# A change to a kernel

A Trainium2 kernel in raw Bass. Each change is traced through the code before it is run; then its result is given, and at the end why.

## The inputs

The reference program's inputs, by name, type and shape:

~~~text
x: float32 [4, 256, 256]
ctx_1024: float32 [4, 4096, 256]
L0_xattn_Wq: float32 [256, 256]
L0_xattn_bq: float32 [256]
L0_xattn_Wk: float32 [256, 256]
L0_xattn_bk: float32 [256]
L0_xattn_Wv: float32 [256, 256]
L0_xattn_bv: float32 [256]
L0_xattn_Wh: float32 [256, 256]
L0_xattn_bh: float32 [256]
L0_attn_Wqkv: float32 [256, 768]
L0_attn_bqkv: float32 [768]
L0_attn_Wout: float32 [256, 256]
L0_attn_bout: float32 [256]
L0_attn_omega: float32 [2, 16, 16, 32]
L0_attn_quad_nodes: float32 [2]
L0_attn_quad_weights: float32 [2]
L0_ffn_w_gate: int32 [768, 256]
L0_ffn_w_up: int32 [768, 256]
L0_ffn_w_down: int32 [256, 768]
~~~

## The kernel

This version passes the check below. Parts that the changes do not touch are left out, as marked.

~~~python
import concourse.bass as bass
from concourse import mybir
from contextlib import ExitStack
FP32 = mybir.dt.float32
FP32R = mybir.dt.float32r
BF16 = mybir.dt.bfloat16
INT32 = mybir.dt.int32
ALU = mybir.AluOpType
ACT = mybir.ActivationFunctionType
AX = mybir.AxisListType
B, S, D = 4, 256, 256
T = 4096
H = 16
DH = D // H
P = 128
CI = D // P
ST = S // P
CH = 512
NCH = T // CH
TT = CH // P
GH = 4
G = H // GH
STEPS = TT * G
PAIRS = TT // 2
QUAD = 2 * 2
M, R = 32, 2
F = R * M
HID = 768
HB = HID // P
EPS = 1e-5
QUANT = 1.0 / 127.0
KEY_PART = (0, 0, 1)
QUERY_PART = (0, 1, 0)
SLOTS = len(KEY_PART)
HALF = H // CI
ROWS = P // 2
SHIFT = 2 * HALF
LAG = 2
NPROB = 4
AHEAD = 5
BANKS_ALONE = 4
SAMPLE = 64
DEN_LEAST, DEN_MOST = 2.0 ** -40, 2.0 ** 40
VALUE_SLOTS = {3: 0, 5: 1}
KEY_SLOTS = {9: 0, 13: 1}
SPLIT_SLOT = 15
SETUP_PASS = 5
UNITS = {0: ("k", 0, 0), 1: ("k", 0, 1), 4: ("k", 1, 0), 5: ("k", 1, 1),
         8: ("v", 0, 0), 10: ("v", 1, 0), 12: ("v", 2, 0), 13: ("v", 3, 0)}
VECTOR_ONLY = ("ln0", "kbd", "qcopy", "qcopy0", "fullmax", "o", "ss0", "ss1", "norm0", "norm1",
               *(f"gate{k}" for k in range(HB)))
HEAD = ["ln0", "ln0T", "q", "kbd", "max0", "max1", "max2", "max3", "maxT"]
HEAD_GENERAL = ["ln0", "ln0T", "q", "qcopy0", "fullmax", "maxT", "qcopy"]
LINEAR = ["feat1", "A0", "A1", "feat2", "A2", "A3", "pv0", "feat3", "A4", "A5", "feat4", "A6", "A7", "pv1", "feat5",
          "A8", "A9", "feat6", "A10", "A11", "pv2", "feat7", "A12", "A13", "A14", "A15", "pv3"]
LINEAR_AT = [QUAD * quad + place for quad in range(10, 22)
             for place in ((2, 3) if quad % QUAD == 0 else (0, 1, 2) if quad % QUAD == 3 else (0, 1))]
AT = {"o": 1, "oT0": 3, "oT1": 4, "yT": 19, "wh": 20, "ln1T": 24, "qk0": 25, "ss0": 25, "qk1": 26, "ss1": 26, "v": 28,
      "norm0": 34, "qkT0": 35, "norm1": 36, "qkT1": 36, "feat0": 37, **dict(zip(LINEAR, LINEAR_AT)),
      "o2T0": 88, "o2T1": 89, "y2T": 92, "wout": 93, "ln2T": 98, "gu0": 99, "gate0": 100, "gu1": 101, "gate1": 104,
      "gu2": 105, "gate2": 108, "gu3": 109, "gate3": 114, "gu4": 115, "gate4": 116, "gu5": 117, "gate5": 120,
      "down": 121}
TAIL = list(AT)
HEAD_AT = {"ln0": 94, "ln0T": 102, "q": 106, "kbd": 110, "max0": 112, "max1": 114, "max2": 116, "max3": 118,
           "maxT": 122}
WARM = {"yT": 18, "ln1T": 10, "qkT0": 15, "qkT1": 11, "y2T": 3, "ln2T": 10, "gu0": 3, "down": 5}
NORMALISED = TAIL.index("oT1") + 1
FEATS = [f"feat{p}" for p in range(H // 2)]
GATES = [f"gu{k}" for k in range(HB)]
ACT_BEHIND = {**{n: 1 - AT[n] % 2 for n in FEATS}, **{n: 1 - AT[n] % 2 for n in GATES}}
NEEDS = {"maxT": "max3", "oT0": "o", "oT1": "o", "qk1": "ln1T", "v": "ln1T", "qkT0": "norm0", "qkT1": "norm1",
# ... lines 72 to 75 left out
class Signals(dict):
    NAMES = ("ctx_in", "ctx_split",
# ... lines 78 to 87 left out
    def __init__(self, sem, prefix, head):
        for name in self.NAMES:
            self[name] = sem(prefix + name)
        self["k_stacked"] = [sem(prefix + "k_stacked0"), sem(prefix + "k_stacked1")]
        self.stages = {
            "product": ([n for n in head if n not in VECTOR_ONLY], [n for n in TAIL if n not in VECTOR_ONLY]),
            "operand": (head, TAIL),
            "powered": (["ln0"], ["wh", "norm0", "norm1", "wout"]),
            "acted": ([], FEATS + GATES), "kfeat": ([], [f"A{h}" for h in range(H)]),
        }
    def at(self, kind, clock, name):
        heads, tails, is_tail = clock
        per_head, per_tail = self.stages[kind]
        total = (per_tail if is_tail else per_head).index(name) + 1
        if per_head:
            total = heads * len(per_head) + total
        if per_tail:
            total = tails * len(per_tail) + total
        return total
    def bank(self, clock, name):
        return self.stages["product"][clock[2]].index(name)
    def ready(self, clock, name, banks):
        stages, products = self.stages["operand"][clock[2]], self.stages["product"][clock[2]]
        i, k = stages.index(name), products.index(name)
        need = NEEDS.get(name)
        i = stages.index(need) if need in stages else i - 1
        if k >= banks:
            i = max(i, stages.index(products[k - banks]))
        return self.at("operand", clock, stages[i])
class Interleaved(Signals):
    def __init__(self, sem, prefix):
        super().__init__(sem, prefix, HEAD)
        self.order = [(0, n) for n in HEAD]
        for b in range(B):
            self.order += [(tail, n) for step in range(BS) for tail, n in stages_of(b, step)]
        self.order += [(B - 1, n) for n in TAIL]
        self.rank = {}
        for kind, (per_head, per_tail) in self.stages.items():
            members = [s for s in self.order if s[1] in per_head or s[1] in per_tail]
            self.rank[kind] = {s: i + 1 for i, s in enumerate(members)}
    def at(self, kind, clock, name):
        return self.rank[kind][(clock[1] if clock[2] else clock[0], name)]
    def ready(self, clock, name, banks):
        batch = clock[1] if clock[2] else clock[0]
        mine = TAIL if clock[2] else HEAD
        need = NEEDS.get(name) or mine[mine.index(name) - 1]
        least = self.rank["operand"][(batch, need)]
        products = [s for s in self.order if s in self.rank["product"]]
        k = products.index((batch, name))
        if banks == 1 and k:
            least = max(least, self.rank["operand"][products[k - 1]])
        elif self.bank(clock, name) >= banks:
            least = max(least, self.rank["operand"][products[k - banks]])
        return least
BS = NCH * STEPS
STACKED = 16 * SLOTS * CI
Q_STACKED = 16 * SLOTS * CI
def stages_of(b, step):
    tails = [(b - 1, n) for n in TAIL if b and AT[n] == step]
    heads = [(b + 1, n) for n in HEAD if b + 1 < B and HEAD_AT[n] == step]
    return tails + heads
def perceiver(nc, x, ctxT, wqT, bq, wkT, bk, wvT, bv, whT, bh, wqkv, bqkv, wout, bout,
              omega, nodes, weights, wgT, wuT, wdT, out):
    ctx = ExitStack()
    with ctx:
        def sb(name, shape, dt=FP32):
            return ctx.enter_context(nc.sbuf_tensor(name, shape, dt))
        def sem(name):
            return ctx.enter_context(nc.semaphore(name))
        def scratch(name, shape, dt):
            return nc.dram_tensor(name, shape, dt, kind="Internal").ap()
# ... lines 159 to 163 left out
        wq_sb, wh_sb, wout_sb = sb("wq_sb", [P, CI, D]), sb("wh_sb", [P, CI, D]), sb("wout_sb", [P, CI, D])
        wqkv_sb = sb("wqkv_sb", [P, CI, 3 * D])
# ... lines 166 to 172 left out
        bqkv_sb = sb("bqkv_sb", [P, 3 * D])
        node, weight = sb("node", [P, 1]), sb("weight", [P, 1])
        node_neg, clip_most, clip_least = sb("node_neg", [P, 1]), sb("clip_most", [P, 1]), sb("clip_least", [P, 1])
        node_amp = sb("node_amp", [P, R])
        half_mask = sb("half_mask", [P, 2])
        head_mask = sb("head_mask", [P, H // 2])
        half_power, root_power = sb("half_power", [P, ST, 2 * H]), sb("root_power", [P, R])
        ident = sb("ident", [P, P])
        ident_heads = sb("ident_heads", [P, DH, HALF])[:, :, :]
        causal = sb("causal", [P, 3 * P])
        ctx_raw = sb("ctx_raw", [P, CI, CH])
        ctx_hi = [sb(f"ctx_hi{i}", [P, CI, CH], FP32R) for i in range(2)]
        ctx_lo = [sb(f"ctx_lo{i}", [P, CI, CH], FP32R) for i in range(2)]
# ... lines 186 to 198 left out
        xs, xn = sb("xs", [P, ST, D]), sb("xn", [P, ST, D])
# ... lines 200 to 202 left out
        veps, rstd = sb("veps", [P, ST]), sb("rstd", [P, ST])
# ... lines 204 to 209 left out
        ss, rnorm = sb("ss", [P, ST, 2 * H]), sb("rnorm", [P, ST, 2 * H])
# ... lines 211 to 217 left out
        hid = flat_amat.rearrange("p (k s) -> p k s", s=S)
        x_parts = [sb("x_hi", [P, CI, S], FP32R)[:, :, :], sb("x_lo", [P, CI, S], FP32R)[:, :, :]]
        gate_e, up = kfeat[:, 0, :, :], kfeat[:, 1, :, :]
        wstage = feat[:, :, :, :].rearrange("p a b c -> p (a b c)")
        wq_rows = kfeat[:, :, :, :].rearrange("p a b c -> p (a b c)")[:, 0:CI * D]
        ps_s = [ctx.enter_context(nc.psum_tensor(f"ps_s{i}", [P, 1024], FP32)) for i in range(2)]
        ps_o = ctx.enter_context(nc.psum_tensor("ps_o", [P, 1024], FP32))
        ps_p = ctx.enter_context(nc.psum_tensor("ps_p", [P, 512], FP32))
        ps_a = ctx.enter_context(nc.psum_tensor("ps_a", [P, 512], FP32))
        wk_in, wq_in, wv_in, b_in, late_in, om_in, i_in, w_ready = (
            sem(n) for n in ("wk_in", "wq_in", "wv_in", "b_in", "late_in", "om_in", "i_in", "w_ready"))
# ... lines 229 to 232 left out
        fast = Interleaved(sem, "f_")
        general = Signals(sem, "g_", HEAD_GENERAL)
        block = ctx.enter_context(nc.Block())
        def looped_passes(eng, body, p0=0):
            body(p0, 0, p0 // 2, True, False)
            with eng.Fori(0, NCH // 2 - 1) as c:
                body(c * 2 + (p0 + 1), 1, c + p0 // 2, False, False)
                body(c * 2 + (p0 + 2), 0, c + (p0 // 2 + 1), False, False)
            body(p0 + NCH - 1, 1, p0 // 2 + NCH // 2 - 1, False, True)
        def bank_of(c, name, clock, alone):
            if not alone or name == "down":
                return ps_a
            k = c.bank(clock, name) % BANKS_ALONE
            return ps_s[k // 2][:, k % 2 * 512:(k % 2 + 1) * 512]
        def head_of(b):
            return (b, b - 1, False)
        def tail_of(b):
            return (b + 2, b, True)
        def stages_at(b, step):
            return [(n, tail_of(of) if n in TAIL else head_of(of)) for of, n in stages_of(b, step)]
        def head_of_step(g, j):
            return j // CI * HALF + CI * g + j % CI
        def head_general(b):
            return (b, b, False)
        def tail_general(b):
            return (b + 1, b, True)
        def wr(a):
            return a.rearrange("(i p) n -> p i n", p=P)
        @block.sync
        def _(sp):
            def reg(value):
                return value if isinstance(value, int) else sp.to_reg(value)
            def address(value):
                return value if isinstance(value, int) else sp.snap(value)
            def wait_all(*pairs):
                pairs = [(s, reg(v)) for s, v in pairs]
                for s, v in pairs:
                    sp.wait_ge(s, v)
            def load_ctx(c, ppb, q):
                b, t0 = address((q // ppb) % B), address((q % NCH) * CH)
                if not (isinstance(q, int) and q == 0):
                    wait_all((c["ctx_split"], q))
                src = ctxT.rearrange("b (i p) t -> p b i t", p=P)
                sp.dma_start(ctx_raw[:, :, :],
                             src[:, bass.ds(b, 1), :, bass.ds(t0, CH)].rearrange("p b i t -> p (b i) t")
                             ).then_inc(c["ctx_in"], 16)
            def write_keys(c, q, par):
                for j in range(CI):
                    wait_all((c["k_out"], q * 2 + (j + (2 if c is general else 1))))
                    sp.dma_start(kscr[par][:, j, :, :].rearrange("i p t -> p i t"),
                                 kparts[:, :, j, :].bitcast(FP32)).then_inc(c["k_written"], 16)
            def stack_keys(c, q, par, used=None):
                wait_all((c["k_written"], q * 32 + 32), *([used] if used else []))
                for j in range(CI):
                    for n in range(SLOTS):
                        row = j * ROWS + SHIFT + n * DH
                        sp.dma_start(kstack[par][row:row + DH, :, :].bitcast(FP32),
                                     kscr[par][KEY_PART[n], j].rearrange("(d h) t -> d h t", d=DH)
                                     ).then_inc(c["k_stacked"][par], 16)
            def load_x(c, b, *waits):
                b = address(b)
                wait_all(*waits)
                sp.dma_start(xs[:, :, :],
                             x[bass.ds(b, 1), :, :].rearrange("b (i p) d -> p (b i) d", p=P)).then_inc(c["x_in"], 16)
            def load_head(c, b, *waits):
                b = address(b)
                wait_all(*waits)
                sp.dma_start(xh[:, :, :],
                             x[bass.ds(b, 1), :, :].rearrange("b (i p) d -> p (b i) d", p=P)).then_inc(c["h_in"], 16)
            def write_queries(c, clock):
                wait_all((c["operand"], c.at("operand", clock, "q")))
                sp.dma_start(qscr.rearrange("i j p s -> p (i j) s"),
                             qparts[:, :, :, :].rearrange("p i j s -> p (i j) s").bitcast(FP32)
                             ).then_inc(c["q_written"], 16)
            def stack_queries(c, heads, into):
                wait_all((c["q_written"], heads * 16 + 16))
                for j in range(CI):
                    for n in range(SLOTS):
                        row = j * ROWS + SHIFT + n * DH
                        sp.dma_start(into[row:row + DH, :, :].bitcast(FP32),
                                     qscr[QUERY_PART[n], j].rearrange("(d h) s -> d h s", d=DH)
                                     ).then_inc(c["q_stacked"], 16)
            def write_output(c, clock):
                wait_all((c["operand"], c.at("operand", clock, "oT1")))
                for t in range(ST):
                    sp.dma_start(oscr[:, t * P:(t + 1) * P, :].rearrange("h s d -> s h d"),
                                 y[:, t, :].rearrange("p (h d) -> p h d", h=H)).then_inc(c["o_written"], 16)
            def regroup_output(c, tails):
                wait_all((c["o_written"], tails * 32 + 32))
                sp.dma_start(y[:, :, :], oscr.rearrange("(t a) (u s) d -> (a u) t (s d)", t=ST, u=S // DH)
                             ).then_inc(c["o_in"], 16)
            def store(c, clock, b):
                b = address(b)
                wait_all((c["operand"], c.at("operand", clock, "down")))
                sp.dma_start(out[bass.ds(b, 1), :, :].rearrange("b (i p) d -> p (b i) d", p=P),
                             y[:, :, :]).then_inc(c["stored"], 16)
            sp.dma_start(wstage[:, 0:CI * D].rearrange("p (i n) -> p i n", i=CI), wr(wkT)).then_inc(wk_in, 16)
            load_ctx(fast, NCH, 0)
            load_head(fast, 0)
            sp.dma_start(b_rows[:, 0:CI], bq).then_inc(b_in, 16)
            sp.dma_start(b_rows[:, CI:2 * CI], bk).then_inc(b_in, 16)
            for t in range(2):
                sp.dma_start(bv_pair[:, t * H:(t + 1) * H, :].rearrange("p h d -> p (h d)"),
                             bv.partition_broadcast(P)).then_inc(b_in, 16)
            sp.dma_start(wq_rows.rearrange("p (i n) -> p i n", i=CI), wr(wqT)).then_inc(wq_in, 16)
            sp.dma_start(wstage[:, CI * D:2 * CI * D].rearrange("p (i n) -> p i n", i=CI), wr(wvT)).then_inc(wv_in, 16)
            load_ctx(fast, NCH, 1)
            write_keys(fast, 0, 0)
            write_queries(fast, head_of(0))
            stack_keys(fast, 0, 0)
            stack_queries(fast, 0, qstacks[0])
            load_ctx(fast, NCH, 2)
            write_keys(fast, 1, 1)
            for b in range(B):
                for p in range(NCH):
                    q = b * NCH + p
                    if p == 0 and b:
                        load_x(fast, b - 1,
                               *([(fast["operand"], fast.at("operand", tail_of(b - 2), "down"))] if b > 1 else []))
                        write_output(fast, tail_of(b - 1))
                    if q + 1 < B * NCH:
                        stack_keys(fast, q + 1, 1 - p % 2, (fast["scores"], q * STEPS) if q else None)
                    if p == 0 and b:
                        regroup_output(fast, b - 1)
                    if q + 3 < B * NCH:
                        load_ctx(fast, NCH, q + 3)
                    if p == 1 and b + 1 < B:
                        load_head(fast, b + 1, (fast["product"], fast.at("product", head_of(b), "ln0T")))
                    if q + 2 < B * NCH:
# ... lines 362 to 374 left out
            with sp.If(sp.value_load(verdict_int[0:1, 0:1]) < 1):
# ... lines 376 to 406 left out
                sp.wait_ge(c["stored"], B * 16 + 16)
                sp.wait_ge(c["k_stacked"][0], (B * NCH + 1) * STACKED)
                sp.wait_ge(c["k_stacked"][1], (B * NCH) * STACKED)
                sp.wait_ge(c["ctx_in"], (2 * B * NCH + 2) * 16)
        @block.tensor
        def _(pe):
# ... lines 413 to 429 left out
            def project_keys(q, j):
                pe.wait_ge(fast["ctx_split"], q + 1)
                if j:
                    pe.wait_ge(fast["k_out"], q * 2 + 1)
                elif q:
                    pe.wait_ge(fast["v_ready"], q * PAIRS)
                for part in range(CI):
                    project(fast, ("k", j, part), q, q % 2)
# ... lines 438 to 451 left out
            def project_free(c, unit, q, vt):
                kind, j, part = unit
                if kind == "k" and part == 0:
                    pe.wait_ge(c["k_out"], q * 2 + (j + 1))
                    if j == 0:
                        pe.wait_ge(c["ctx_split"], q + 1)
                        pe.wait_ge(c["v_ready"], vt + 1)
                elif kind == "v":
                    pe.wait_ge(c["v_ready"], vt + (j + 1))
                    if j == 0:
                        pe.wait_ge(c["k_out"], q * 2 + 3)
            def transpose_blocks(bank, src):
                for i in range(CI):
                    for s in range(ST):
                        last = nc.tensor.transpose(bank[:, i * S + s * P:i * S + (s + 1) * P],
                                                   src[:, s, i * P:(i + 1) * P], ident[:, :])
                return last
            def rows(bank, w, n, col=0):
                for t in range(ST):
                    for k in range(CI):
                        last = mm(bank[:, t * n:(t + 1) * n], xT[:, k, t * P:(t + 1) * P], w[:, k, col:col + n],
                                  start=k == 0, stop=k == CI - 1)
                return last
# ... lines 475 to 546 left out
            def down_part(c, k, bank, clock=None):
                if clock is not None:
                    pe.wait_ge(c["operand"], c.at("operand", clock, f"gate{k}"))
                for t in range(ST):
                    last = mm(bank[:, t * D:(t + 1) * D], hid[:, k, t * P:(t + 1) * P], wd_sb[:, k, :],
                              start=k + t == 0, stop=k == HB - 1, skip_group_check=True)
                return last
            def warm(bank, count):
                for _ in range(count):
                    mm(bank[:, 0:P], ident[:, :], ident[:, :], start=True, stop=True)
            def products(c, names, clock, alone=False):
                for name in names:
                    if alone and c is fast:
                        warm(ps_o, WARM.get(name, 0))
                    if alone and name[:4] == "gate" and name != "gate0":
                        down_part(c, int(name[4:]) - 1, ps_a, clock)
                    if name not in VECTOR_ONLY:
                        stage(c, name, clock, alone)
# ... lines 565 to 578 left out
            def score(c, s, par, queries):
                i, g = s // G, s % G
                for j in (0, 2, 1, 3):
                    half, u = divmod(head_of_step(g, j), HALF)
                    rows = slice(half * ROWS, (half + 1) * ROWS)
                    last = mm(ps_s[s % 2][:, j * S:(j + 1) * S],
                              kstack[par][rows, u, i * P:(i + 1) * P], queries[rows, u, :], start=True, stop=True)
                last.then_inc(c["scores"], 1)
# ... lines 587 to 603 left out
            def fast_scores(b, q, s):
                n = q * STEPS + s
                if n >= LAG:
                    pe.wait_ge(fast["exp_done"], n - LAG + 1)
                score(fast, s, q % 2, qstacks[b % 2])
            def fast_values(n):
                b, q, s = n // BS, n // STEPS, n % STEPS
                if b and n % BS == 0:
                    pe.wait_ge(fast["operand"], fast.at("operand", tail_of(b - 1), "o"))
                value_product(fast, n, s, q % 2, q % NCH == 0, q % NCH == NCH - 1, q * TT + s // G)
            def fast_slot(b, p, s):
                q = b * NCH + p
                if s in VALUE_SLOTS and q + 1 < B * NCH:
                    project_values(q + 1, VALUE_SLOTS[s])
                if s in KEY_SLOTS and q + 2 < B * NCH:
                    project_keys(q + 2, KEY_SLOTS[s])
                for name, clock in stages_at(b, p * STEPS + s):
                    products(fast, [name], clock)
# ... lines 622 to 641 left out
            for b in range(B):
                for p in range(NCH):
                    q = b * NCH + p
                    if p == 0:
                        pe.wait_ge(fast["q_stacked"], (b + 1) * Q_STACKED)
                        pe.wait_ge(fast["operand"], fast.at("operand", head_of(b), "maxT"))
                    if p == 0 and b == 1:
                        pe.wait_ge(late_in, 16 * 15)
                        pe.wait_ge(w_ready, 1)
                    pe.wait_ge(fast["k_stacked"][p % 2], (q // 2 + 1) * STACKED)
                    for s in range(0, STEPS, QUAD):
                        n = q * STEPS + s
# ... lines 654 to 673 left out
            with pe.If(pe.value_load(verdict_int[0:1, 0:1]) < 1):
# ... lines 675 to 681 left out
                with pe.Fori(0, B) as b:
                    products(c, ["ln0T", "q"], head_general(b))
                    def maximum_pass(p, par, half, first, last_chunk):
                        pe.wait_ge(c["k_stacked"][par], (b * NCH + half) * STACKED + STACKED)
                        if first:
                            pe.wait_ge(c["operand"], c.at("operand", head_general(b), "qcopy0"))
                        q, n0 = b * (2 * NCH) + p, b * BS + p * STEPS
                        for s in range(STEPS):
# ... lines 690 to 704 left out
                    def general_attend(p, par, half, first, last_chunk):
                        attend_pass(c, b, b * (2 * NCH) + p, b * BS + (p - NCH) * STEPS,
                                    b * (NCH * TT) + (p - NCH) * TT, b * NCH + half, par, first, last_chunk,
                                    not last_chunk)
                    looped_passes(pe, general_attend, NCH)
                    products(c, TAIL, tail_general(b), True)
        @block.gpsimd
        def _(pool):
            pool.memset(om_sb[:, :, :], 0.0).then_inc(setup_pool, 1)
            pool.memset(ident[:, :], 0.0)
            pool.memset(causal[:, :], 1.0)
            pool.memset(half_power[:, :, :], -0.5)
            pool.memset(root_power[:, :], 0.5).then_inc(setup_pool, 1)
            pool.drain()
            pool.affine_select(out=ident[:, :], in_=ident[:, :], compare_op=ALU.not_equal, fill=1.0,
                               base=0, pattern=[[-1, P]], channel_multiplier=1).then_inc(setup_pool, 1)
            for k in (0, 2):
                blk = causal[:, k * P:(k + 1) * P]
                last = pool.affine_select(out=blk, in_=blk, compare_op=ALU.is_ge, fill=0.0,
                                          base=0, pattern=[[1, P]], channel_multiplier=-1)
            last.then_inc(setup_pool, 1)
            def power(c, name, clock):
                pool.wait_ge(c["variance"], c.at("powered", clock, name))
                if name[:4] == "norm":
                    n = int(name[4:])
                    pool.tensor_tensor(rnorm[:, n, :], ss[:, n, :], half_power[:, n, :], ALU.pow
                                       ).then_inc(c["powered"], 1)
                else:
                    pool.tensor_tensor(rstd[:, :], veps[:, :], half_power[:, :, 0], ALU.pow
                                       ).then_inc(c["powered"], 1)
            power(fast, "ln0", head_of(0))
            pool.wait_ge(setup_dve, 4)
            pool.wait_ge(fast["k_stacked"][1], STACKED)
            for dst, src in ((wh_sb, whT), (wout_sb, wout), (wqkv_sb, wqkv)):
                pool.dma_start(dst[:, :, :], wr(src)).then_inc(late_in, 16)
            for dst, src in ((bh_sb, bh), (bout_sb, bout), (bqkv_sb, bqkv), (node_amp, nodes)):
                pool.dma_start(dst[:, :], src.partition_broadcast(P)).then_inc(late_in, 16)
            for k in range(2 * R):
                r = k % R
                pool.dma_start(node[k * M:(k + 1) * M, :], nodes[r:r + 1].partition_broadcast(M)).then_inc(late_in, 16)
                pool.dma_start(weight[k * M:(k + 1) * M, :], weights[r:r + 1].partition_broadcast(M)).then_inc(late_in, 16)
            for h in range(H):
                row, col = (h % 8) * DH, (h % 2) * F
                pool.dma_start(om_sb[row:row + DH, h // 2, col:col + F],
                             omega[h * DH:(h + 1) * DH, :]).then_inc(om_in, 16)
            pool.dma_start(wg_int, wr(wgT)).then_inc(i_in, 16)
            for k in range(CI):
                pool.dma_start(wu_int[k], wuT[k * P:(k + 1) * P, :]).then_inc(i_in, 16)
            pool.dma_start(wd_sb[:, :, :].bitcast(INT32), wr(wdT)).then_inc(i_in, 16)
            def masked(c, p, clock):
                pool.wait_ge(c["acted"], c.at("acted", clock, f"feat{p}"))
                for k in range(2):
                    pool.tensor_tensor(kfeat[:, p % 2, k, :], feat[:, p % 2, 1, :],
                                       half_mask[:, k:k + 1].to_broadcast([P, S]), ALU.mult
                                       ).then_inc(c["kfeat"], 1)
            def stage(c, name, clock):
                if name in FEATS:
                    masked(c, FEATS.index(name), clock)
                elif name in ("ln0", "wh", "norm0", "norm1", "wout"):
                    power(c, name, clock)
            pool.wait_ge(setup_pow, 1)
            pool.tensor_tensor(node_amp[:, :], node_amp[:, :], root_power[:, :], ALU.pow).then_inc(setup_pow, 1)
            for b in range(B):
                for step in range(BS):
                    for name, clock in stages_at(b, step):
                        stage(fast, name, clock)
            for name in TAIL:
                stage(fast, name, tail_of(B - 1))
            pool.wait_ge(judged, 3)
            with pool.If(pool.value_load(verdict_int[0:1, 0:1]) < 1):
                pool.wait_ge(fast["landed"], 1)
                with pool.Fori(0, B) as b:
                    power(general, "ln0", head_general(b))
# ... lines 778 to 780 left out
        def _(act):
            def probabilities(c, n, s):
                act.wait_ge(c["scores"], n + 1)
                act.wait_ge(c["pv_done"], n + 1)
                nc.scalar.activation(probs[s % NPROB][:, :], ps_s[s % 2][:, :], ACT.Exp,
                                     scale=float(DH) ** -0.5).then_inc(c["exp_done"], 1)
            def stage(c, name, clock, alone=False):
                if name in FEATS:
                    p = FEATS.index(name)
                    act.wait_ge(c["operand"], c.at("operand", clock, name))
                    nc.scalar.activation(feat[:, p % 2, :, :], feat[:, p % 2, :, :], ACT.Exp, bias=node_neg[:, :]
                                         ).then_inc(c["acted"], 1)
                else:
                    k = GATES.index(name)
                    act.wait_ge(c["product"], c.at("product", clock, name))
                    bank = bank_of(c, name, clock, alone)
                    nc.scalar.activation(gate_e[:, k % 2, :], bank[:, 0:S], ACT.Exp, scale=-QUANT)
                    nc.scalar.activation(up[:, k % 2, :], bank[:, S:2 * S], ACT.Copy).then_inc(c["acted"], 1)
            def loop_of_steps(c, b):
                with act.Fori(0, 2) as half:
                    for s in range(BS // 2):
                        probabilities(c, b * BS + half * (BS // 2) + s, s % STEPS)
            act.wait_ge(setup_dve, 2)
# ... lines 804 to 808 left out
            for n in range(B * BS):
                act.wait_ge(fast["scores"], n + 1)
                if n >= AHEAD:
                    act.wait_ge(fast["pv_done"], n - AHEAD + 1)
                nc.scalar.activation(probs[n % AHEAD][:, :], ps_s[n % 2][:, :], ACT.Exp,
                                     scale=float(DH) ** -0.5).then_inc(fast["exp_done"], 1)
                for name in FEATS + GATES:
                    if n >= BS and AT[name] + ACT_BEHIND[name] == n % BS:
# ... lines 817 to 828 left out
        def _(dve):
            v = nc.vector
            def cut(hi, lo, src):
                v.tensor_copy(hi, src)
                dve.drain()
                return v.tensor_tensor(lo, src, hi.bitcast(FP32), ALU.subtract)
            def split_ctx(c, q, par):
                dve.wait_ge(c["ctx_in"], q * 16 + 16)
                cut(ctx_hi[par][:, :, :], ctx_lo[par][:, :, :], ctx_raw[:, :, :]).then_inc(c["ctx_split"], 1)
            def keys_out(c, q, j):
                dve.wait_ge(c["k_proj"], q * 2 + (j + 1))
                if j == 0 and not (isinstance(q, int) and q == 0):
                    dve.wait_ge(c["k_written"], q * 32)
                bias = bk_sb[:, j:j + 1]
                v.tensor_scalar(kparts[:, 0, j, :], ps_p[:, :], bias, None, ALU.add)
                dve.drain()
                v.scalar_tensor_tensor(kparts[:, 1, j, :], ps_p[:, :], bias, kparts[:, 0, j, :].bitcast(FP32),
                                       ALU.add, ALU.subtract).then_inc(c["k_out"], 1)
            def values_out(c, vt, tile, par, steps_before):
                dve.wait_ge(c["v_proj"], vt + (tile + 1))
                if tile == 0 and steps_before is not None:
                    dve.wait_ge(c["pv_done"], steps_before + NPROB)
                v.tensor_tensor(values[par][:, tile, :, 0:DH],
                                ps_p[:, 0:D].rearrange("p (h d) -> p h d", h=H),
                                bv_sb[:, :].rearrange("p (h d) -> p h d", h=H), ALU.add).then_inc(c["v_ready"], 1)
            def fast_values_out(q, pair):
                dve.wait_ge(fast["v_proj"], q * PAIRS + pair + 1)
                if pair == 0 and q >= 2:
                    dve.wait_ge(fast["pv_done"], (q - 1) * STEPS)
                v.tensor_tensor(values[q % 2][:, 2 * pair:2 * pair + 2, :, 0:DH].rearrange("p t h d -> p (t h) d"),
                                ps_p[:, :].rearrange("p (n d) -> p n d", d=DH), bv_pair[:, :, :],
                                ALU.add).then_inc(fast["v_ready"], 1)
            def layernorm(c, name, clock):
                src, dst = (xh, xh) if name == "ln0" else (xs, xn)
# ... lines 863 to 867 left out
                dve.drain()
                v.tensor_scalar(veps[:, :], mv[:, :, 1], EPS, None, ALU.add).then_inc(c["variance"], 1)
                dve.wait_ge(c["powered"], c.at("powered", clock, name))
                for t in range(ST):
                    last = v.tensor_scalar(dst[:, t, :], src[:, t, :], mv[:, t, 0:1], rstd[:, t:t + 1],
                                           ALU.subtract, ALU.mult)
                return last
            def normalise(bank, t, floor):
                heads = bank[:, :].rearrange("p (h c) -> p h c", c=32)
                if floor is None:
                    v.tensor_scalar(den_in[:, 0, :], heads[:, :, DH], DEN_LEAST, DEN_MOST, ALU.max, ALU.min)
                    v.reciprocal(rden[:, :], heads[:, :, DH])
                    dve.drain()
                    v.tensor_tensor(den_in[:, 1, :], den_in[:, 0, :], heads[:, :, DH], ALU.is_equal)
                    dve.drain()
                    v.tensor_reduce(den_ok[:, 1:2], den_in[:, 1, :], AX.X, ALU.min)
                    dve.drain()
                    v.tensor_tensor(den_ok[:, 0:1], den_ok[:, 0:1], den_ok[:, 1:2], ALU.min)
                else:
                    v.tensor_scalar(rden[:, :], heads[:, :, DH], floor, None, ALU.max)
                    dve.drain()
                    v.reciprocal(rden[:, :], rden[:, :])
                    dve.drain()
                    return v.tensor_tensor(y[:, t, :].rearrange("p (h d) -> p h d", d=DH), heads[:, :, 0:DH],
                                           rden[:, :].unsqueeze(2).to_broadcast([P, H, DH]), ALU.mult)
                by_half = bank[:, :].rearrange("p (g a e c) -> p a g e c", a=CI, e=CI, c=32)
                scale = rden[:, :].rearrange("p (g a e) -> p a g e", a=CI, e=CI)
                for a in range(CI):
                    last = v.tensor_tensor(y[:, t, a * P:(a + 1) * P].rearrange("p (g e d) -> p g e d", e=CI, d=DH),
                                           by_half[:, a, :, :, 0:DH],
                                           scale[:, a, :, :].unsqueeze(3).to_broadcast([P, G, CI, DH]), ALU.mult)
                return last
            def both_parts():
                each = neg_max[:, :, :, :, :].rearrange("p t j a h -> p (t j) a h")
                return v.tensor_copy(each[:, :, 1, :], each[:, :, 0, :])
            def stage(c, name, clock, alone=False):
# ... lines 904 to 911 left out
                    v.tensor_tensor(xs[:, :, :], xs[:, :, :], (bh_sb if name == "wh" else bout_sb)[:, :].unsqueeze(1)
                                    .to_broadcast([P, ST, D]), ALU.add)
                    dve.drain()
                if name not in VECTOR_ONLY:
                    bank = bank_of(c, name, clock, alone)
                    dve.wait_ge(c["product"], c.at("product", clock, name))
                if name == "ln0":
                    dve.wait_ge(c["h_in"], clock[0] * 16 + 16)
# ... lines 920 to 977 left out
                        dve.sem_inc(c["operand"], 1)
# ... lines 979 to 998 left out
                elif kind == "ss":
                    sq = feat[:, n, :, :].rearrange("p b s -> p (b s)")
                    v.tensor_tensor(sq, qk[:, n, :], qk[:, n, :], ALU.mult)
                    dve.drain()
                    v.tensor_reduce(ss[:, n, :], sq.rearrange("p (h d) -> p h d", d=DH), AX.X, ALU.add)
                    dve.drain()
                    v.tensor_scalar(ss[:, n, :], ss[:, n, :], 1e-24, None, ALU.max).then_inc(c["variance"], 1)
                    dve.sem_inc(c["operand"], 1)
                    return
                elif kind == "norm":
                    dve.wait_ge(c["powered"], c.at("powered", clock, name))
                    qk3 = qk[:, n, :].rearrange("p (h d) -> p h d", d=DH)
                    last = v.tensor_tensor(qk3, qk3, rnorm[:, n, :].unsqueeze(2).to_broadcast([P, 2 * H, DH]), ALU.mult)
                elif kind == "qkT":
                    last = v.tensor_copy(qkT[:, :, n * P:(n + 1) * P], bank[:, :].rearrange("p (i s) -> p i s", i=4))
                elif kind == "feat":
                    v.tensor_scalar(feat[:, n % 2, :, :].rearrange("p a s -> p (a s)"), bank[:, :],
                                    clip_most[:, :], clip_least[:, :], ALU.min, ALU.max).then_inc(c["operand"], 1)
                    return
                elif kind == "A":
                    last = v.tensor_tensor(amat[:, n % GH, :], bank[:, 0:3 * P], causal[:, :], ALU.mult)
                elif kind == "pv":
                    last = v.tensor_copy(o_sb[:, n, :], bank[:, 0:S])
                elif kind == "gu":
                    dve.wait_ge(c["acted"], c.at("acted", clock, name))
                    last = v.tensor_tensor(hid[:, n, :], up[:, n % 2, :], bank[:, 0:S], ALU.mult)
                elif kind == "gate":
                    e = gate_e[:, n % 2, :]
                    v.tensor_scalar(e, e, 1.0, None, ALU.add)
                    dve.drain()
                    v.reciprocal(e, e)
                    dve.drain()
                    last = v.tensor_tensor(hid[:, n, :], hid[:, n, :], e, ALU.mult)
                elif name == "down":
                    last = v.scalar_tensor_tensor(y[:, :, :], bank[:, :].rearrange("p (t d) -> p t d", t=ST),
                                                  QUANT ** 3, xs[:, :, :], ALU.mult, ALU.add)
                last.then_inc(c["operand"], 1)
            for i in range(2):
                v.memset(values[i][:, :, :, DH:DH + 1], 1.0)
            v.memset(ps_o[:, :], 0.0)
            v.memset(v1[:, :, :, DH:32], 0.0)
            v.memset(half_mask[:, :], 0.0)
# ... lines 1041 to 1049 left out
            def by_dims(rows):
                return rows.rearrange("p (a h d) -> p a d h", h=HALF, d=DH)
            def by_heads(w):
                return w[:, :, :].rearrange("p i (j d h) -> p (i j) d h", j=CI, d=DH)
# ... lines 1054 to 1078 left out
            def setup_tail():
                dve.wait_ge(late_in, 16 * 15)
                v.tensor_scalar(node_amp[:, :], node_amp[:, :], 0.0, 2.0, ALU.max, ALU.mult).then_inc(setup_pow, 1)
                v.tensor_scalar(node_neg[:, :], node[:, :], -1.0, None, ALU.mult)
                v.tensor_scalar(clip_most[:, :], node[:, :], 20.0, None, ALU.add)
                v.tensor_scalar(clip_least[:, :], node[:, :], -20.0, None, ALU.add)
                for k in range(2):
                    v.tensor_scalar(half_mask[k * F:(k + 1) * F, k:k + 1], weight[k * F:(k + 1) * F, :],
                                    0.0, 1.0 / M, ALU.max, ALU.mult)
                dve.wait_ge(setup_pow, 2)
                dve.wait_ge(om_in, 16 * H)
                om = om_sb[:, :, :].rearrange("p h (k r m) -> p (h k) r m", r=R, m=M)
                for r in range(R):
                    v.tensor_scalar(om[:, :, r, :], om[:, :, r, :], node_amp[:, r:r + 1], None, ALU.mult)
                dve.wait_ge(i_in, 16 * (CI + 2))
                v.tensor_copy(wg_r[:, :, :], wg_int)
                for k in range(CI):
                    v.tensor_copy(wu_r[:, k, :], wu_int[k])
                v.tensor_copy(wd_sb[:, :, :], wd_sb[:, :, :].bitcast(INT32))
                dve.drain()
                dve.sem_inc(w_ready, 1)
            def fast_slot(b, p, s):
                q = b * NCH + p
                if b == 0 and p == SETUP_PASS and s == 0:
                    setup_tail()
                if s in VALUE_SLOTS and q + 1 < B * NCH:
                    fast_values_out(q + 1, VALUE_SLOTS[s])
                if s in KEY_SLOTS and q + 2 < B * NCH:
                    keys_out(fast, q + 2, KEY_SLOTS[s])
                for name, clock in stages_at(b, p * STEPS + s):
                    stage(fast, name, clock)
                if s == SPLIT_SLOT and q + 3 < B * NCH:
                    split_ctx(fast, q + 3, 1 - p % 2)
# ... lines 1112 to 1158 left out
                    def general_attend(p, par, half, first, last_chunk):
                        q = b * (2 * NCH) + p
                        for j in range(CI):
                            keys_out(c, q + 1, j)
                        if not last_chunk:
                            for tile in range(TT):
                                values_out(c, b * (NCH * TT) + (p - NCH + 1) * TT, tile, 1 - par,
                                           b * BS + (p - NCH) * STEPS)
                        split_ctx(c, q + 2, par)
# ... lines 1168 to 1170 left out
def kernel(**inputs):
# ... lines 1172 to 1187 left out
    aps = [nc.dram_tensor(k, a.shape, mybir.dt.from_np(a.dtype), kind="ExternalInput").ap()
           for k, a in arrays.items()]
    out = nc.dram_tensor("out", (B, S, D), FP32, kind="ExternalOutput").ap()
# ... lines 1191 to 1194 left out
~~~

## The check

Each version is built for the chip and then run in the instruction-level simulator with its race detector on. The run must end, and the outputs must be finite and agree with the reference within bounds. A version can fail by a data race, a semaphore race, a deadlock, NaN or inf, wrong values, a read of memory that it has not written, or a refusal by the build. The simulator fills memory that was never written with NaN and refuses most reads of bytes that still belong to an earlier tile. The race detector takes semaphore waits and drains, with what follows from them, as order. Queue order serves between TensorE's matmuls and transposes, except in the row-tile case below; on another engine it does not order a compute instruction's write after an earlier compute instruction's read, whatever the distance. It also counts as data races, when nothing orders them, two engines on one PSUM bank and 32-partition quadrant, reads included; two matmuls from different row tiles of one tiling mode into one bank and quadrant; and two Pool instructions in which different Q7 cores both read or both write the same 16 partitions, the cores being counted from each operand's start partition. A wait on an engine's compute instruction covers its earlier compute instructions. Most reads of SBUF or PSUM bytes last written under another tensor's name are refused, padding included.

## Change 1, to the kernel above

~~~diff
--- before.py
+++ after.py
@@ -28,6 +28,7 @@
 HID = 768
 HB = HID // P
 EPS = 1e-5
+ROOT_SEED, ROOT_STEPS = float(0x5F3759DF), 3
 QUANT = 1.0 / 127.0
 KEY_PART = (0, 0, 1)
 QUERY_PART = (0, 1, 0)
@@ -44,7 +45,7 @@
 VALUE_SLOTS = {3: 0, 5: 1}
 KEY_SLOTS = {9: 0, 13: 1}
 SPLIT_SLOT = 15
-SETUP_PASS = 5
+SETUP_PASS = 6
 UNITS = {0: ("k", 0, 0), 1: ("k", 0, 1), 4: ("k", 1, 0), 5: ("k", 1, 1),
          8: ("v", 0, 0), 10: ("v", 1, 0), 12: ("v", 2, 0), 13: ("v", 3, 0)}
 VECTOR_ONLY = ("ln0", "kbd", "qcopy", "qcopy0", "fullmax", "o", "ss0", "ss1", "norm0", "norm1",
@@ -57,8 +58,8 @@
              for place in ((2, 3) if quad % QUAD == 0 else (0, 1, 2) if quad % QUAD == 3 else (0, 1))]
 AT = {"o": 1, "oT0": 3, "oT1": 4, "yT": 19, "wh": 20, "ln1T": 24, "qk0": 25, "ss0": 25, "qk1": 26, "ss1": 26, "v": 28,
       "norm0": 34, "qkT0": 35, "norm1": 36, "qkT1": 36, "feat0": 37, **dict(zip(LINEAR, LINEAR_AT)),
-      "o2T0": 88, "o2T1": 89, "y2T": 92, "wout": 93, "ln2T": 98, "gu0": 99, "gate0": 100, "gu1": 101, "gate1": 104,
-      "gu2": 105, "gate2": 108, "gu3": 109, "gate3": 114, "gu4": 115, "gate4": 116, "gu5": 117, "gate5": 120,
+      "o2T0": 88, "o2T1": 89, "y2T": 91, "wout": 92, "ln2T": 96, "gu0": 99, "gate0": 100, "gu1": 101, "gate1": 104,
+      "gu2": 105, "gate2": 108, "gu3": 109, "gate3": 113, "gu4": 115, "gate4": 116, "gu5": 117, "gate5": 120,
       "down": 121}
 TAIL = list(AT)
 HEAD_AT = {"ln0": 94, "ln0T": 102, "q": 106, "kbd": 110, "max0": 112, "max1": 114, "max2": 116, "max3": 118,
@@ -92,7 +93,7 @@
         self.stages = {
             "product": ([n for n in head if n not in VECTOR_ONLY], [n for n in TAIL if n not in VECTOR_ONLY]),
             "operand": (head, TAIL),
-            "powered": (["ln0"], ["wh", "norm0", "norm1", "wout"]),
+            "powered": (["ln0"], ["wh", "wout"]),
             "acted": ([], FEATS + GATES), "kfeat": ([], [f"A{h}" for h in range(H)]),
         }
     def at(self, kind, clock, name):
@@ -176,7 +177,7 @@
         node_amp = sb("node_amp", [P, R])
         half_mask = sb("half_mask", [P, 2])
         head_mask = sb("head_mask", [P, H // 2])
-        half_power, root_power = sb("half_power", [P, ST, 2 * H]), sb("root_power", [P, R])
+        half_power, root_power = sb("half_power", [P, ST]), sb("root_power", [P, R])
         ident = sb("ident", [P, P])
         ident_heads = sb("ident_heads", [P, DH, HALF])[:, :, :]
         causal = sb("causal", [P, 3 * P])
@@ -346,13 +347,12 @@
             for b in range(B):
                 for p in range(NCH):
                     q = b * NCH + p
+                    if q + 1 < B * NCH:
+                        stack_keys(fast, q + 1, 1 - p % 2, (fast["scores"], q * STEPS) if q else None)
                     if p == 0 and b:
                         load_x(fast, b - 1,
                                *([(fast["operand"], fast.at("operand", tail_of(b - 2), "down"))] if b > 1 else []))
                         write_output(fast, tail_of(b - 1))
-                    if q + 1 < B * NCH:
-                        stack_keys(fast, q + 1, 1 - p % 2, (fast["scores"], q * STEPS) if q else None)
-                    if p == 0 and b:
                         regroup_output(fast, b - 1)
                     if q + 3 < B * NCH:
                         load_ctx(fast, NCH, q + 3)
@@ -713,7 +713,7 @@
             pool.memset(om_sb[:, :, :], 0.0).then_inc(setup_pool, 1)
             pool.memset(ident[:, :], 0.0)
             pool.memset(causal[:, :], 1.0)
-            pool.memset(half_power[:, :, :], -0.5)
+            pool.memset(half_power[:, :], -0.5)
             pool.memset(root_power[:, :], 0.5).then_inc(setup_pool, 1)
             pool.drain()
             pool.affine_select(out=ident[:, :], in_=ident[:, :], compare_op=ALU.not_equal, fill=1.0,
@@ -725,17 +725,11 @@
             last.then_inc(setup_pool, 1)
             def power(c, name, clock):
                 pool.wait_ge(c["variance"], c.at("powered", clock, name))
-                if name[:4] == "norm":
-                    n = int(name[4:])
-                    pool.tensor_tensor(rnorm[:, n, :], ss[:, n, :], half_power[:, n, :], ALU.pow
-                                       ).then_inc(c["powered"], 1)
-                else:
-                    pool.tensor_tensor(rstd[:, :], veps[:, :], half_power[:, :, 0], ALU.pow
-                                       ).then_inc(c["powered"], 1)
+                pool.tensor_tensor(rstd[:, :], veps[:, :], half_power[:, :], ALU.pow).then_inc(c["powered"], 1)
             power(fast, "ln0", head_of(0))
             pool.wait_ge(setup_dve, 4)
             pool.wait_ge(fast["k_stacked"][1], STACKED)
-            for dst, src in ((wh_sb, whT), (wout_sb, wout), (wqkv_sb, wqkv)):
+            for dst, src in ((wh_sb, whT), (wout_sb, wout)):
                 pool.dma_start(dst[:, :, :], wr(src)).then_inc(late_in, 16)
             for dst, src in ((bh_sb, bh), (bout_sb, bout), (bqkv_sb, bqkv), (node_amp, nodes)):
                 pool.dma_start(dst[:, :], src.partition_broadcast(P)).then_inc(late_in, 16)
@@ -743,13 +737,18 @@
                 r = k % R
                 pool.dma_start(node[k * M:(k + 1) * M, :], nodes[r:r + 1].partition_broadcast(M)).then_inc(late_in, 16)
                 pool.dma_start(weight[k * M:(k + 1) * M, :], weights[r:r + 1].partition_broadcast(M)).then_inc(late_in, 16)
+            pool.wait_ge(fast["k_stacked"][0], 2 * STACKED)
+            pool.dma_start(wqkv_sb[:, :, :], wr(wqkv)).then_inc(late_in, 16)
             for h in range(H):
                 row, col = (h % 8) * DH, (h % 2) * F
                 pool.dma_start(om_sb[row:row + DH, h // 2, col:col + F],
                              omega[h * DH:(h + 1) * DH, :]).then_inc(om_in, 16)
+            pool.wait_ge(fast["k_stacked"][1], 2 * STACKED)
             pool.dma_start(wg_int, wr(wgT)).then_inc(i_in, 16)
+            pool.wait_ge(fast["k_stacked"][0], 3 * STACKED)
             for k in range(CI):
                 pool.dma_start(wu_int[k], wuT[k * P:(k + 1) * P, :]).then_inc(i_in, 16)
+            pool.wait_ge(fast["k_stacked"][1], 3 * STACKED)
             pool.dma_start(wd_sb[:, :, :].bitcast(INT32), wr(wdT)).then_inc(i_in, 16)
             def masked(c, p, clock):
                 pool.wait_ge(c["acted"], c.at("acted", clock, f"feat{p}"))
@@ -760,7 +759,7 @@
             def stage(c, name, clock):
                 if name in FEATS:
                     masked(c, FEATS.index(name), clock)
-                elif name in ("ln0", "wh", "norm0", "norm1", "wout"):
+                elif name in ("ln0", "wh", "wout"):
                     power(c, name, clock)
             pool.wait_ge(setup_pow, 1)
             pool.tensor_tensor(node_amp[:, :], node_amp[:, :], root_power[:, :], ALU.pow).then_inc(setup_pow, 1)
@@ -794,7 +793,7 @@
                     k = GATES.index(name)
                     act.wait_ge(c["product"], c.at("product", clock, name))
                     bank = bank_of(c, name, clock, alone)
-                    nc.scalar.activation(gate_e[:, k % 2, :], bank[:, 0:S], ACT.Exp, scale=-QUANT)
+                    nc.scalar.activation(gate_e[:, k % 2, :], bank[:, 0:S], ACT.Tanh, scale=QUANT / 2)
                     nc.scalar.activation(up[:, k % 2, :], bank[:, S:2 * S], ACT.Copy).then_inc(c["acted"], 1)
             def loop_of_steps(c, b):
                 with act.Fori(0, 2) as half:
@@ -872,6 +871,16 @@
                     last = v.tensor_scalar(dst[:, t, :], src[:, t, :], mv[:, t, 0:1], rstd[:, t:t + 1],
                                            ALU.subtract, ALU.mult)
                 return last
+            def inverse_root(r, a, t):
+                v.tensor_scalar(r.bitcast(INT32), a.bitcast(INT32), -0.5, ROOT_SEED, ALU.mult, ALU.add)
+                for _ in range(ROOT_STEPS):
+                    dve.drain()
+                    v.scalar_tensor_tensor(t, a, -0.5, r, ALU.mult, ALU.mult)
+                    dve.drain()
+                    v.tensor_tensor(t, t, r, ALU.mult)
+                    dve.drain()
+                    last = v.scalar_tensor_tensor(r, t, 1.5, r, ALU.add, ALU.mult)
+                return last
             def normalise(bank, t, floor):
                 heads = bank[:, :].rearrange("p (h c) -> p h c", c=32)
                 if floor is None:
@@ -1002,11 +1011,10 @@
                     dve.drain()
                     v.tensor_reduce(ss[:, n, :], sq.rearrange("p (h d) -> p h d", d=DH), AX.X, ALU.add)
                     dve.drain()
-                    v.tensor_scalar(ss[:, n, :], ss[:, n, :], 1e-24, None, ALU.max).then_inc(c["variance"], 1)
-                    dve.sem_inc(c["operand"], 1)
-                    return
+                    v.tensor_scalar(ss[:, n, :], ss[:, n, :], 1e-24, None, ALU.max)
+                    dve.drain()
+                    last = inverse_root(rnorm[:, n, :], ss[:, n, :], sq[:, 0:2 * H])
                 elif kind == "norm":
-                    dve.wait_ge(c["powered"], c.at("powered", clock, name))
                     qk3 = qk[:, n, :].rearrange("p (h d) -> p h d", d=DH)
                     last = v.tensor_tensor(qk3, qk3, rnorm[:, n, :].unsqueeze(2).to_broadcast([P, 2 * H, DH]), ALU.mult)
                 elif kind == "qkT":
@@ -1023,15 +1031,11 @@
                     dve.wait_ge(c["acted"], c.at("acted", clock, name))
                     last = v.tensor_tensor(hid[:, n, :], up[:, n % 2, :], bank[:, 0:S], ALU.mult)
                 elif kind == "gate":
-                    e = gate_e[:, n % 2, :]
-                    v.tensor_scalar(e, e, 1.0, None, ALU.add)
-                    dve.drain()
-                    v.reciprocal(e, e)
-                    dve.drain()
-                    last = v.tensor_tensor(hid[:, n, :], hid[:, n, :], e, ALU.mult)
+                    last = v.scalar_tensor_tensor(hid[:, n, :], gate_e[:, n % 2, :], 1.0, hid[:, n, :],
+                                                  ALU.add, ALU.mult)
                 elif name == "down":
                     last = v.scalar_tensor_tensor(y[:, :, :], bank[:, :].rearrange("p (t d) -> p t d", t=ST),
-                                                  QUANT ** 3, xs[:, :, :], ALU.mult, ALU.add)
+                                                  QUANT ** 3 / 2, xs[:, :, :], ALU.mult, ALU.add)
                 last.then_inc(c["operand"], 1)
             for i in range(2):
                 v.memset(values[i][:, :, :, DH:DH + 1], 1.0)
~~~

### Trace

1. The diff in order:
 - `ROOT_SEED`, `ROOT_STEPS`: new constants for a root on VectorE.
 - `SETUP_PASS` 5 → 6: the pass of batch 0 in which VectorE runs `setup_tail`.
 - `AT`: y2T 92→91, wout 93→92, ln2T 98→96, gate3 114→113.
 - `"powered"`: norm0 and norm1 leave the list.
 - `half_power`: shape [P, ST, 32] → [P, ST], with its memset and `power` following.
 - Sync: `stack_keys(q+1)` now precedes `load_x` and `write_output`.
 - Pool setup: the wqkv DMA moves behind a new wait; three more waits stand before wg, wu and wd.
 - ScalarE: gate uses Tanh with `QUANT / 2` into `gate_e`.
 - VectorE: `inverse_root`; `ss` writes `rnorm`; `norm` loses its wait; `gate` becomes one instruction; `down` is halved.

2. Constants. TT = 512/128 = 4, G = 4, STEPS = 16, NCH = 8, BS = 128. Pass 5 covers steps 80..95 and pass 6 covers 96..111. STACKED = 16·3·2 = 96, which matches six DMAs of 16 in `stack_keys`.

3. `late_in` count. Pool now issues 2 (wh, wout) + 4 (bh, bout, bqkv, node_amp) + 2·4 (node, weight) + 1 (wqkv) = 15. `dve.wait_ge(late_in, 16 * 15)` and the same wait on PE are still met. `i_in` has 1 + 2 + 1 = 4 DMAs against `16 * (CI + 2)` = 64, which agrees.

4. New Pool waits. `k_stacked[0] >= 2*STACKED` is chunk 2, stacked in iteration q=1. `k_stacked[1] >= 2*STACKED` is chunk 3, from q=2. `k_stacked[0] >= 3*STACKED` is chunk 4, from q=3. `k_stacked[1] >= 3*STACKED` is chunk 5, from q=4 after `scores` reaches 64. Could these wait on something Pool must supply first? Up to that point the batch 0 head needs only the `setup_pool` instructions and the earlier `power(fast, "ln0", head_of(0))`, issued before all of them. PE waits for chunk 5 on entering pass 5, so Pool passes the last one around the start of pass 5. These waits close.

5. What Pool waits on next: `pool.wait_ge(setup_pow, 1)`, then the node_amp power, and only then `for b in range(B): for step in range(BS)`. The printed increment that gives `setup_pow` its first count is `v.tensor_scalar(node_amp...).then_inc(setup_pow, 1)` in `setup_tail`. The Pool power reads the node_amp which that instruction clamps and doubles, so the count has to come from there. `setup_tail` is called by `if b == 0 and p == SETUP_PASS and s == 0`: step 80 before, step 96 now.

6. Does VectorE need anything from Pool's loop before step 96? `HEAD_AT` has `"ln0": 94` and is not in the diff. `stages_of(0, 94)` gives heads `(1, "ln0")`, since 1 < B. Step 94 is pass 5, s = 14, so VectorE's `fast_slot(0, 5, 14)` runs `stage(fast, "ln0", head_of(1))`. The layernorm increments `variance` and then does `dve.wait_ge(c["powered"], c.at("powered", clock, name))`. In the interleaved rank, `powered` is 1 for batch 0's ln0 and 2 for batch 1's ln0, because no tail stage stands in batch 0's steps. VectorE waits for `powered >= 2`.

7. Who gives the second count? Only `power(fast, "ln0", head_of(1))`, reached in Pool's loop at step 94, behind `setup_pow >= 1`. Pool therefore waits for VectorE to reach step 96, and VectorE waits at step 94 for Pool. Before the change, `setup_tail` ran at step 80, fourteen steps earlier, and no such cycle existed. The Trainium skill says each engine has its own instruction stream and synchronises only through semaphores, so neither stream can step past its wait. Could another engine raise either semaphore? `powered` is incremented by Pool alone in the printed code. Part of `layernorm` and the VectorE pass loop are left out, but the wait is printed, and `fast_slot` follows `p * STEPS + s` as PE's does. The cycle stands.

8. Sync reorder. `stack_keys(q+1)` needs `k_written` from `write_keys(q+1)`, issued earlier, and `scores` q·16 from the previous pass. `load_x` still waits for `down` of tail b−2, the last printed reader of `xs`. `regroup_output` still follows `write_output` and waits for `o_written`. This closes.

9. `inverse_root`. For a power such as ss = 1, the bits 0x3F800000 times −0.5 plus 0x5F3759DF give the usual seed, rounded in fp32. The update is r·(1.5 − 0.5·a·r²), which has the right sign. The temporary `sq[:, 0:2 * H]` is reused after the drained reduce. `rnorm[:, 0]` is followed by ss1's drains. `rnorm[:, 1]` is last written at step 26; `keys_out` drains at step 29, before norm1 at 36. In the closing tail, qkT0's product wait lies between the write and norm1, and that product needs norm0's `operand` count. This closes.

10. Gate. g·u·(1 + tanh(g/2))/2 equals silu(g)·u, and the missing half sits in `QUANT ** 3 / 2`. The scale `QUANT / 2` is right. The values hold, and the skill's table sets put tanh beside exp.

11. The removed drains in `gate` also stood between gu's write of `hid[:, n, :]` and gate's read of it. The skill warns that a VectorE read-after-write is not made safe by queue order alone. gu0 at step 99 and gate0 at 100 have `fast_slot` code between them, and in the closing tail gate follows gu directly. The top of `stage` (lines 904 to 911) is partly left out and may drain. This remains a possible race, first reached in batch 1 at step 100.

12. The moved steps: y2T 91, wout 92, ln2T 96 and gate3 113 keep the order of `TAIL`, and `self.order` is rebuilt from the same tables. wout's power on Pool at 92 precedes ln0 at 94 on both engines in batches 1 and 2. This closes.

13. Ranking. The VectorE/Pool cycle occurs in batch 0 at step 94 on every schedule, before any tail runs. The possible gate race lies more than a hundred steps later. The forecast is a hang: VectorE on `powered >= 2`, Pool on `setup_pow >= 1`, with PE and ScalarE stopping behind them.

Verdict before the run: it deadlocks (chance of passing: 4 in 100).

### Result

The version deadlocked.

~~~text
DeadlockException: Deadlock detected!
simulate(): machine quiescent with 55 timeline(s) still parked — deadlock:
  core 0 I-11004: parked on SemWait { wait: SyncWait { sync_type: semaphore, id: 111, ant_name: Some("setup_pow"), wait_mode: sem_ge_imm, wait_value: Some(1), wait_reg: None }, receive_overhead_ns: 35 }
  core 0 I-11508: parked on SemWait { wait: SyncWait { sync_type: semaphore, id: 121, ant_name: Some("f_scores"), wait_mode: sem_ge_imm, wait_value: Some(103), wait_reg: None }, receive_overhead_ns: 4 }
  core 0 I-13539: parked on SemWait { wait: SyncWait { sync_type: semaphore, id: 137, ant_name: Some("f_powered"), wait_mode: sem_ge_imm, wait_value: Some(2), wait_reg: None }, receive_overhead_ns: 7 }
[cut]
~~~

## Trying a fix

Steps 6 and 7 found this: `setup_pow` parked at 1 is Pool's wait, `f_powered` parked at 2 is VectorE's ln0 at step 94. `f_scores` at 103 is ScalarE, starved behind them. Moving `"ln0"` past step 96 keeps the new `SETUP_PASS = 6`.

~~~diff
--- before.py
+++ after.py
@@ -63,5 +63,5 @@
       "down": 121}
 TAIL = list(AT)
-HEAD_AT = {"ln0": 94, "ln0T": 102, "q": 106, "kbd": 110, "max0": 112, "max1": 114, "max2": 116, "max3": 118,
+HEAD_AT = {"ln0": 97, "ln0T": 102, "q": 106, "kbd": 110, "max0": 112, "max1": 114, "max2": 116, "max3": 118,
            "maxT": 122}
 WARM = {"yT": 18, "ln1T": 10, "qkT0": 15, "qkT1": 11, "y2T": 3, "ln2T": 10, "gu0": 3, "down": 5}
~~~

`setup_tail` now runs at step 96, before VectorE asks for `powered` 2 at step 97, so Pool can enter its loop. ln0 still precedes ln0T at 102; from batch 1 it follows ln2T at 96, and the ranks are rebuilt alike for every engine. The main risk is the second fault the hang may hide: gate reads `hid` after gu with no printed drain. The unprinted top of `stage` likely drains, since ss reads `qk` directly after qk. Chance of passing: 72 in 100.

The patched version passed the check.

The run confirms that the cycle is gone and that no second fault stood behind it here; nothing was run on a chip. The patch cures the fault and adds no wait. All of the change stays; ln0 now has five steps before ln0T at 102 instead of eight. Calling `setup_tail` at step 80 again would also remove this cycle (not run). It cannot move to any earlier step at will: it waits for `i_in`, and Pool's last load for that count waits for chunk 5's keys, which Sync stacks only after 64 scores. That the top of `stage` drains was a guess at left-out lines, and the pass alone does not prove it.

## Why change 1 failed

The rule comes from the code, two in-order streams each waiting for a later instruction of the other, and the message bears it out. Before the change, the place of `setup_tail()` ahead of batch 1's ln0 on VectorE protected these lines; no semaphore did. A chip would hang too (not run): these are plain semaphore waits, and the Trainium skill's page "Debugging Trainium Hangs" names an unsatisfiable set of waits as a cause.

The trace in hindsight. The forecast before the run of the change was right, and steps 5 to 7 decided it. Step 9's "`keys_out` drains at step 29" holds, since 29 is p = 1, s = 13, a key slot. Step 12's order of wout's power before ln0 in batches 1 and 2 holds, and it still holds with ln0 at 97. Step 11 is false in "have `fast_slot` code between them": step 100 has s = 4, neither a value nor a key slot, so outside `stage` the printed `fast_slot` issues no VectorE instruction between gu0 and gate0. Step 11 rested on left-out lines at the top of `stage`; its gate race was not reached in the failing run. The patched version has the same gate lines and passed, so the checker found no race there.

To carry over. When a set-up block that feeds another engine is moved later in a step schedule, find the first step at which its own engine waits for something that the other engine issues only behind its wait for the block, and check that the block still comes before that step. A wait for work that the other engine issues ahead of its own wait closes no cycle through that wait.
